# A change to a kernel

A Trainium2 kernel in raw Bass. Each change is traced through the code before it is run; then its result is given, and at the end why.

## The inputs

The reference program's inputs, by name, type and shape:

~~~text
x: float32 [32, 512, 512]
ctx_1024: float32 [32, 512, 512]
L0_xattn_q_norm_g: float32 [512]
L0_xattn_q_norm_b: float32 [512]
L0_xattn_kv_norm_g: float32 [512]
L0_xattn_kv_norm_b: float32 [512]
L0_xattn_Wq: float32 [512, 512]
L0_xattn_Wk: float32 [512, 512]
L0_xattn_Wv: float32 [512, 512]
L0_xattn_Wo: float32 [512, 512]
L0_xattn_bo: float32 [512]
~~~

## The kernel

This version passes the check below.

~~~python
from contextlib import ExitStack
import concourse.bass as bass
from concourse import mybir
ALU = mybir.AluOpType
ACT = mybir.ActivationFunctionType
AX_X = mybir.AxisListType.X
AX_XY = mybir.AxisListType.XY
F32 = mybir.dt.float32
F32R = mybir.dt.float32r
P = 128
D = 512
NC = D // P
HEADS = 16
DH = D // HEADS
NZ = D // DH
HU = P // DH
NU = HEADS // HU
KROWS = 3 * DH
SROW = KROWS
SHIFTS = P - SROW
SCALE = float(DH) ** -0.5
EPS = 1e-5
PARTS = 3
OVER_BATCH = ("v", "o", "gelu", "res_add", "store", "res", "load", "ln", "la", "lv", "norm", "x", "first_res")
ORDER = {
    "pe": (
        "v*3 q*2 st*2 q k*2 st*2 k st*2 s z pv st*2 s v st v s st v st*2 o s o s*2 st*2 o s*2 o st*2 pv s*2 o s o "
        "s o s*2 o*2 s*2 pv*2 m",
        "o*2 q o st q st k q st k*2 st s*2 x st*2 s pv z st s st x s st x st pv s st s st x s st s st x st s st "
        "pv s x s*3 x s*2 pv m",
        "x q*3 st*2 k st z st*2 k st*2 k st*2 s*2 pv s st s st s st s st s st s st s st pv s*2 pv s*5 pv m",
        "k*3 q st q st*2 q st*2 v st v st*2 pv s st s st s st*2 z st s st s v s st*2 s pv s*2 pv s*2 v s*2 v s*2 "
        "v s pv m",
    ),
    "act": (
        "v st*2 q st*2 k st*5 split st v st*2 norm st*2 gelu*2 st norm st gelu mh mx*4",
        "gelu st norm q st norm st*2 k x norm st*4 x*2 st*4 x st*2 norm x norm*2 x st*2 x mh x mx*4 split",
        "q st*9 k st*5 split st*2 mh mx*4",
        "st k st*7 q st*6 v st*2 v mh split mx*4",
    ),
    "dve": (
        "q ln la k zt s zr zb lv cn ln*2 s la*2 s ln s*2 lv s lv la s ln s*3 lv s*6 md ln ml la",
        "lv ln la q ln la s lv*2 la k s*2 x zt s lv zr s x*2 s*2 zb s*2 x s x s*6 x md x ml cn",
        "x q zt zr zb cn s*8 k s*8 md ml",
        "k s q s*2 zt s zr s*3 zb s*9 md cn ml",
    ),
    "pool": (
        "ln split ln res_add add res_add add ln add ln res_add ln add*3",
        "ln*2 add*2 ln add*4 split",
        "add*3 split add*3 res_add",
        "add*6 split",
    ),
    "sp": (
        "load*8 store rq res rk store",
        "rq rk",
        "res store rk rq first_res",
        "store rq first_res rk",
    ),
}
def items(engine):
    orders = [order.split() for order in ORDER[engine]]
    early = sum(int(t.partition("*")[2] or 1) for t in orders[NU - 1] if t.partition("*")[0] == "v")
    steps, of_batch = [], {"v": early}
    for s, order in enumerate(orders):
        of_step, step = {}, []
        if s == NU - 1:
            of_batch["v"] = 0
        for token in order:
            kind, _, times = token.partition("*")
            for _i in range(int(times or 1)):
                count = of_batch if kind in OVER_BATCH else of_step
                i = count.get(kind, 0)
                count[kind] = i + 1
                if kind in ("st", "s"):
                    step.append((kind, i // NC, i % NC))
                elif engine == "pe" and kind in ("q", "k", "v", "o"):
                    step.append((kind, i // PARTS, i % PARTS))
                else:
                    step.append((kind, i, 0))
        steps.append(step)
    return steps
PLAN = {engine: items(engine) for engine in ORDER}
for _n in range(2 * NC):
    for _s in range(NU):
        if ("x", _n, 0) in PLAN["pe"][_s]:
            assert _s > 1 or PLAN["pe"][_s].index(("x", _n, 0)) > PLAN["pe"][1].index(
                ("q" if _n < NC else "k", 0, PARTS - 1))
AFTER_ST = []
for _s in range(NU):
    _last = PLAN["pe"][_s].index(("st", NC - 1, HU - 1))
    AFTER_ST.append(next(_n for _kind, _n, _part in PLAN["pe"][_s][_last:] if _kind == "pv"))
GEN = []
GEN_AT = {}
for _s in range(NU):
    for _kind, _n, _part in PLAN["pe"][_s]:
        if _part == 0 and _kind in ("v", "o", "x"):
            GEN_AT[(_kind, _n)] = len(GEN)
            GEN.append((_kind, {"v": _s // (NU - 1), "o": -1, "x": 1}[_kind], _n, 2 * NC if _kind == "x" else NC))
        if _part == 0 and _kind in ("q", "k", "m", "z"):
            _off = _s + {"q": 2, "k": 2, "m": 1, "z": -1}[_kind]
            GEN_AT[(_kind, _off % NU)] = len(GEN)
            GEN.append((_kind, _off // NU, _off % NU, NU))
assert len(GEN) % 2 == 0
def build(nc, x, ctx_in, q_g, q_b, kv_g, kv_b, wq, wk, wv, wo, bo, out):
    B = x.shape[0]
    with ExitStack() as es:
        def sb(name, shape, dt=F32):
            return es.enter_context(nc.sbuf_tensor(name, shape, dt))
        def ps(name):
            return es.enter_context(nc.psum_tensor(name, [P, D], F32))
        def sem(name):
            return es.enter_context(nc.semaphore(name))
        w_hl = {n: sb(f"w_{n}", [P, 2, NC, D], F32R) for n in "qkvo"}
        q_stack = sb("q_stack", [P, 2, HU, D], F32R)
        k_stack = sb("k_stack", [P, 2, HU, D], F32R)
        q_nat = sb("q_nat", [P, 2, D], F32R)
        k_nat = sb("k_nat", [P, 2, D], F32R)
        xt = {"x": sb("xT", [P, 2, NC, D], F32R), "c": sb("cT", [P, 2, NC, D], F32R)}
        v_sb = sb("v_sb", [P, NC, D])
        probs = sb("probs", [P, NC, HU, D])
        ctx_hl = sb("ctx_hl", [P, 2, NU, D], F32R)
        ctx_n = sb("ctx_n", [P, D])
        tok = sb("tok", [P, 2 * NC, D])
        res = sb("res", [P, 2, D])
        act_out = sb("act_out", [P, D])
        bias_rows = sb("bias_rows", [P, D], F32R)
        bias_pick = sb("bias_pick", [P, P], F32R)
        z_inv = sb("z_inv", [P, NZ])
        ident = sb("ident", [P, P])
        ones = sb("ones", [P, DH])
        maxes = sb("maxes", [P, 2, P])
        max_cut = sb("max_cut", [P, P], F32R)
        max_hl = sb("max_hl", [P, P], F32R)
        cut_sign = sb("cut_sign", [P, 1])
        low_row = sb("low_row", [P, 1])
        chunk_mask = sb("chunk_mask", [P, NC])
        head_mask = sb("head_mask", [P, HU])
        stats = sb("stats", [P, 8, 6])
        moments = sb("moments", [P, 8, 2])
        neg_shift = sb("neg_shift", [P, 8])
        var_eps = sb("var_eps", [P, 8])
        neg_mean = sb("neg_mean", [P, 8])
        spare = sb("spare", [P, 8])
        rstd = sb("rstd", [P, 8])
        minus_half = sb("minus_half", [P, 1])
        bias_q = sb("bias_q", [P, NU])
        bias_k = sb("bias_k", [P, NU])
        bias_nat = sb("bias_nat", [P, 3, NU])
        norm_cols = sb("norm_cols", [P, 4, NC])
        score = [ps(f"score{i}") for i in range(NC)]
        ctx_ps = [ps(f"ctx{i}") for i in range(2)]
        gen = [ps(f"gen{i}") for i in range(2)]
        full = {k: sem(f"{k}_in_psum") for k in "vomzxqk"}
        free = {k: sem(f"{k}_out_of_psum") for k in "vomzxqk"}
        st_full = sem("st_full")
        s_full = sem("s_full")
        exp_done = sem("exp_done")
        max_done = sem("max_done")
        pv_done = sem("pv_done")
        q_hi = sem("q_hi")
        k_hi = sem("k_hi")
        x_hi = sem("x_hi")
        max_cut_done = sem("max_cut_done")
        max_copied = sem("max_copied")
        shift_rows = sem("shift_rows")
        mask_made = sem("mask_made")
        stack_used = sem("stack_used")
        q_stacked = sem("q_stacked")
        k_stacked = sem("k_stacked")
        pool_added = sem("pool_added")
        ctx_read = sem("ctx_read")
        ctx_hi = sem("ctx_hi")
        ctx_split = sem("ctx_split")
        res_loaded = [sem(f"res_loaded{i}") for i in range(2)]
        act_out_free = sem("act_out_free")
        stored = [sem(f"stored{i}") for i in range(2)]
        tile_loaded = [sem(f"tile_loaded{i}") for i in range(8)]
        ln_stats = sem("ln_stats")
        ln_aggr = sem("ln_aggr")
        ln_var = sem("ln_var")
        ln_rstd = sem("ln_rstd")
        ln_done = sem("ln_done")
        ln_shift = sem("ln_shift")
        z_inverted = sem("z_inverted")
        z_spread = sem("z_spread")
        consts = sem("consts")
        w_loaded = sem("w_loaded")
        cols_loaded = sem("cols_loaded")
        bias_mm = sem("bias_mm")
        bias_cols = sem("bias_cols")
        bias_placed = sem("bias_placed")
        bo_mm = sem("bo_mm")
        bo_row = sem("bo_row")
        bo_hi = sem("bo_hi")
        bo_lo = sem("bo_lo")
        bo_placed = sem("bo_placed")
        w_scaled = sem("w_scaled")
        w_hi = sem("w_hi")
        w_ready = sem("w_ready")
        x_v = x.rearrange("b (i p) d -> (b i) p d", p=P)
        c_v = ctx_in.rearrange("b (i p) d -> (b i) p d", p=P)
        out_v = out.rearrange("b (i p) d -> (b i) p d", p=P)
        def known(b):
            return isinstance(b, int)
        def raw(ap):
            return ap.bitcast(F32)
        def valid(b):
            return not known(b) or 0 <= b < B
        def wait(eng, s, value):
            assert known(value) or value.min_val > 0
            if not known(value) or value > 0:
                eng.wait_ge(s, value)
        def unit(b, s, off):
            return b + (s + off) // NU, (s + off) % NU
        def gen_at(kind, n):
            return gen[GEN_AT[(kind, n)] % 2]
        def gen_bank(eng, b, kind, n):
            back = GEN_AT[(kind, n)] - 2
            while back > -3 * len(GEN):
                kind2, off, n2, per = GEN[back % len(GEN)]
                b2 = b + off + back // len(GEN)
                if valid(b2):
                    wait(eng, free[kind2], b2 * per + n2 + 1)
                    break
                back -= 2
            return gen_at(kind, n)
        def by_head(name, ap):
            return ap.rearrange("p (u j d) -> p u j d", j=HU, d=DH) if name in "qk" else ap
        def by_dim(name, ap):
            return ap.rearrange("p (u d j) -> p u j d", j=HU, d=DH) if name in "qk" else ap
        def all_batches(eng, batch):
            batch(-1)
            batch(0)
            with eng.Fori(1, B - 1) as b:
                batch(b)
            batch(B - 1)
            batch(B)
        block = es.enter_context(nc.Block())
        @block.sync
        def _(sp):
            for n, w in enumerate((wo, wq, wk, wv)):
                sp.dma_start(probs[:, n], w.rearrange("(c p) n -> p c n", p=P)).then_inc(w_loaded, 16)
            sp.wait_ge(bias_cols, 3)
            for n, dst in enumerate((bias_q, bias_k)):
                for j in range(HU):
                    sp.dma_start(dst[j:P - HU + j + 1:HU, :],
                                 bias_nat[DH * j:DH * (j + 1), n, :]).then_inc(bias_placed, 16)
            sp.wait_ge(bo_lo, 1)
            sp.wait_ge(consts, 11)
            for part in range(2):
                sp.dma_start(raw(bias_rows[part:part + 1, :]), raw(k_nat[0:1, part, :])).then_inc(bo_placed, 16)
            def load_tile(b, i):
                if valid(b - 1):
                    wait(sp, full["x"], 8 * (b - 1) + i + 1)
                src = x_v[NC * b + i] if i < NC else c_v[NC * b + i - NC]
                sp.dma_start(tok[:, i, :], src).then_inc(tile_loaded[i], 16)
            def load_residual(b, i):
                sp.dma_start(res[:, i % 2, :], x_v[NC * b + i]).then_inc(res_loaded[i % 2], 16)
            def restack(u, nat, stack, parts, done):
                for third, part in enumerate(parts):
                    sp.dma_start(raw(stack[DH * third:DH * (third + 1), u % 2, :, :]),
                                 raw(nat[:, part, :])).then_inc(done, 16)
            def batch(b):
                for s in range(NU):
                    b1, u1 = unit(b, s, 1)
                    b2, u2 = unit(b, s, 2)
                    for kind, n, part in PLAN["sp"][s]:
                        if kind == "load" and valid(b + 1):
                            load_tile(b + 1, n)
                        if kind in ("rq", "rk") and valid(b2):
                            which = kind[1]
                            wait(sp, free[which], NU * b2 + u2 + 1)
                            wait(sp, stack_used, NU * b2 + u2 + 1)
                            if which == "q":
                                restack(u2, q_nat, q_stack, (0, 0, 1), q_stacked)
                            else:
                                restack(u2, k_nat, k_stack, (0, 1, 0), k_stacked)
                        if kind == "res" and valid(b - 1):
                            wait(sp, stored[n], 16 * (2 * (b - 1) + 1))
                            load_residual(b - 1, 2 + n)
                        if kind == "first_res" and valid(b):
                            wait(sp, stored[n], 16 * (2 * b))
                            load_residual(b, n)
                        if kind == "store" and valid(b - 1):
                            wait(sp, act_out_free, 4 * (b - 1) + n + 2)
                            sp.dma_start(out_v[NC * (b - 1) + n], res[:, n % 2, :]).then_inc(stored[n % 2], 16)
            all_batches(sp, batch)
            for i in range(2):
                sp.wait_ge(stored[i], 16 * 2 * B)
        @block.gpsimd
        def _(pool):
            pool.memset(ident[:], 0.0).then_inc(consts, 1)
            pool.memset(ones[:], 1.0).then_inc(consts, 1)
            pool.memset(minus_half[:], -0.5).then_inc(consts, 1)
            pool.memset(raw(bias_rows[:]), 0.0).then_inc(consts, 1)
            pool.memset(raw(bias_pick[:]), 0.0).then_inc(consts, 1)
            pool.memset(low_row[:], 0.0).then_inc(consts, 1)
            pool.memset(act_out[:], 0.0).then_inc(act_out_free, 1)
            pool.wait_ge(consts, 6)
            pool.wait_ge(act_out_free, 1)
            pool.memset(cut_sign[:], 1.0).then_inc(consts, 1)
            pool.memset(raw(bias_pick[0:2, :]), 1.0).then_inc(consts, 1)
            pool.wait_ge(consts, 8)
            pool.affine_select(out=ident[:], in_=ident[:], compare_op=ALU.not_equal, fill=1.0, base=0,
                               pattern=[[-1, P]], channel_multiplier=1).then_inc(consts, 1)
            pool.wait_ge(consts, 9)
            pool.affine_select(out=cut_sign[:], in_=cut_sign[:], compare_op=ALU.is_ge, fill=-1.0,
                               base=SROW + SHIFTS // 2 - 1, pattern=[[0, 1]], channel_multiplier=-1).then_inc(consts, 1)
            pool.wait_ge(consts, 10)
            pool.affine_select(out=low_row[:], in_=low_row[:], compare_op=ALU.is_ge, fill=1.0,
                               base=SROW + SHIFTS // 2 - 1, pattern=[[0, 1]], channel_multiplier=-1).then_inc(consts, 1)
            def add(t, n):
                c, half = n // 2, n % 2
                heads = slice(HU // 2 * half, HU // 2 * (half + 1))
                wait(pool, exp_done, 16 * t + HU * (c + 1) + 2 * (half + 1))
                wait(pool, pv_done, 4 * t + c + 2)
                if c > 0:
                    wait(pool, pool_added, 6 * t + n - 1)
                pool.tensor_tensor(probs[:, c + 1, heads], probs[:, c + 1, heads], probs[:, c, heads],
                                   ALU.add).then_inc(pool_added, 1)
            def batch(b):
                for s in range(NU):
                    bp, up = unit(b, s, -1)
                    for kind, n, part in PLAN["pool"][s]:
                        if kind == "add" and valid(b):
                            add(NU * b + s, n)
                        if kind == "ln" and valid(b + 1):
                            k = 8 * (b + 1) + n
                            wait(pool, ln_var, k + 1)
                            wait(pool, ln_done, k - 7)
                            pool.tensor_tensor(rstd[:, n:n + 1], var_eps[:, n:n + 1], minus_half[:],
                                               ALU.pow).then_inc(ln_rstd, 1)
                            wait(pool, ln_rstd, k + 1)
                            pool.tensor_tensor(neg_shift[:, n:n + 1], neg_mean[:, n:n + 1], rstd[:, n:n + 1],
                                               ALU.mult).then_inc(ln_shift, 1)
                        if kind == "res_add" and valid(b - 1):
                            wait(pool, free["o"], 4 * (b - 1) + n + 1)
                            wait(pool, res_loaded[n % 2], 16 * (2 * (b - 1) + n // 2 + 1))
                            pool.tensor_tensor(res[:, n % 2], res[:, n % 2], act_out[:], ALU.add).then_inc(act_out_free, 1)
                        if kind == "split" and valid(bp):
                            wait(pool, ctx_hi, NU * bp + up + 1)
                            pool.tensor_tensor(ctx_hl[:, 1, up], ctx_n[:], raw(ctx_hl[:, 0, up]),
                                               ALU.subtract).then_inc(ctx_split, 1)
            all_batches(pool, batch)
        @block.scalar
        def _(act):
            for n, col in enumerate((q_g, q_b, kv_g, kv_b)):
                act.dma_start(norm_cols[:, n, :], col.rearrange("(c p) -> p c", p=P),
                              allow_slow_non_contiguous=True).then_inc(cols_loaded, 16)
            act.dma_start(ctx_n[0:1, :], bo.rearrange("(a n) -> a n", a=1)).then_inc(cols_loaded, 16)
            act.wait_ge(w_loaded, 16 * 4)
            for n, name in enumerate("oqkv"):
                for c in range(NC):
                    if n > 0:
                        act.wait_ge(w_scaled, NC * (n - 1) + c + 1)
                    act.activation(by_dim(name, w_hl[name][:, 0, c, :]), by_head(name, probs[:, n, c, :]),
                                   ACT.Identity).then_inc(w_hi, 1)
            act.wait_ge(bo_row, 1)
            act.activation(k_nat[0:1, 0, :], ctx_n[0:1, :], ACT.Identity).then_inc(bo_hi, 1)
            act.wait_ge(bo_placed, 32)
            act.wait_ge(bias_placed, 16 * 2 * HU)
            act.wait_ge(mask_made, 1)
            def batch(b):
                for s in range(NU):
                    t = NU * b + s
                    b1, u1 = unit(b, s, 1)
                    b2, u2 = unit(b, s, 2)
                    bp, up = unit(b, s, -1)
                    for kind, n, part in PLAN["act"][s]:
                        if kind == "st" and valid(b):
                            if n < 3 and part % 2 == 0:
                                wait(act, pool_added, 6 * (t - 1) + 2 * n + part // 2 + 1)
                            if n == 3 and part == 0:
                                wait(act, full["z"], t)
                            i = HU * n + part
                            wait(act, st_full, 16 * t + i + 1)
                            act.activation(probs[:, n, part, :], score[i % 2][:], ACT.Exp,
                                           scale=SCALE).then_inc(exp_done, 1)
                        if kind == "split" and valid(bp):
                            wait(act, ctx_read, NU * bp + up + 1)
                            if up == 0:
                                wait(act, full["o"], NC * b)
                            act.activation(ctx_hl[:, 0, up, :], ctx_n[:], ACT.Identity).then_inc(ctx_hi, 1)
                        bv = b + (s == NU - 1)
                        if kind == "v" and valid(bv):
                            wait(act, full["v"], 4 * bv + n + 1)
                            wait(act, pv_done, 16 * (bv - 1) + 12 + n + 1)
                            act.activation(v_sb[:, n, :], gen_at("v", n)[:], ACT.Identity).then_inc(free["v"], 1)
                        if kind == "gelu" and valid(b - 1):
                            wait(act, full["o"], 4 * (b - 1) + n + 1)
                            wait(act, act_out_free, 4 * (b - 1) + n + 1)
                            act.activation(act_out[:], gen_at("o", n)[:], ACT.Gelu).then_inc(free["o"], 1)
                        if kind == "norm" and valid(b + 1):
                            tile = tok[:, n, :]
                            wait(act, ln_shift, 8 * (b + 1) + n + 1)
                            act.activation(tile, tile, ACT.Identity, bias=neg_shift[:, n:n + 1],
                                           scale=rstd[:, n:n + 1]).then_inc(ln_done, 1)
                        if kind == "x" and valid(b + 1):
                            wait(act, full["x"], 8 * (b + 1) + n + 1)
                            act.activation(xt["x" if n < NC else "c"][:, 0, :, P * (n % NC):P * (n % NC + 1)],
                                           gen_at("x", n)[:].rearrange("p (c n) -> p c n", c=NC),
                                           ACT.Identity).then_inc(x_hi, 1)
                        if kind == "q" and valid(b2):
                            wait(act, full["q"], NU * b2 + u2 + 1)
                            wait(act, q_stacked, 48 * (NU * b2 + u2))
                            act.activation(q_nat[:, 0, :], gen_at("q", u2)[:], ACT.Identity,
                                           bias=bias_q[:, u2:u2 + 1]).then_inc(q_hi, 1)
                        if kind == "k" and valid(b2):
                            wait(act, full["k"], NU * b2 + u2 + 1)
                            wait(act, k_stacked, 48 * (NU * b2 + u2))
                            act.activation(k_nat[:, 0, :], gen_at("k", u2)[:], ACT.Identity,
                                           bias=bias_k[:, u2:u2 + 1]).then_inc(k_hi, 1)
                        if kind == "mh" and valid(b1):
                            wait(act, full["m"], NU * b1 + u1 + 1)
                            wait(act, free["m"], NU * b1 + u1)
                            act.activation(max_cut[SROW:P, :], gen_at("m", u1)[SROW:P, 0:P], ACT.Identity,
                                           scale=cut_sign[SROW:P, 0:1]).then_inc(max_cut_done, 1)
                        if kind == "mx" and valid(b1):
                            wait(act, free["m"], NU * b1 + u1 + 1)
                            act.activation(q_stack[SROW:P, u1 % 2, :, P * n:P * (n + 1)],
                                           raw(max_hl[SROW:P, :]).unsqueeze(1).to_broadcast([SHIFTS, HU, P]),
                                           ACT.Identity, scale=chunk_mask[SROW:P, n:n + 1]).then_inc(shift_rows, 1)
            all_batches(act, batch)
        @block.vector
        def _(dve):
            dve.memset(maxes[:], 0.0)
            dve.memset(z_inv[:], 1.0).then_inc(stack_used, 2)
            dve.wait_ge(consts, 11)
            dve.tensor_reduce(chunk_mask[:], ident[:].rearrange("p (g c) -> p c g", c=NC), AX_X,
                              ALU.add).then_inc(mask_made, 1)
            dve.tensor_reduce(head_mask[:], ident[:].rearrange("p (g h c) -> p h g c", h=HU, c=NC), AX_XY,
                              ALU.add).then_inc(mask_made, 1)
            dve.wait_ge(mask_made, 2)
            for slot in range(2):
                dve.tensor_copy(k_stack[SROW:P, slot, :, :],
                                head_mask[SROW:P, :].unsqueeze(2).to_broadcast([SHIFTS, HU, D])).then_inc(mask_made, 1)
            dve.wait_ge(mask_made, 4)
            dve.wait_ge(cols_loaded, 16 * 5)
            dve.wait_ge(w_loaded, 16 * 4)
            def low_weights(n, name):
                for c in range(NC):
                    dve.wait_ge(w_hi, NC * n + c + 1)
                    dve.tensor_tensor(by_dim(name, w_hl[name][:, 1, c, :]), by_head(name, probs[:, n, c, :]),
                                      by_dim(name, raw(w_hl[name][:, 0, c, :])), ALU.subtract).then_inc(w_ready, 1)
            low_weights(0, "o")
            for n, (name, gain) in enumerate((("q", 0), ("k", 2), ("v", 2))):
                dve.wait_ge(bias_mm, n + 1)
                dve.tensor_copy(bias_nat[:, n, :], score[n][:, 0:NU]).then_inc(bias_cols, 1)
                for c in range(NC):
                    w = probs[:, n + 1, c, :]
                    dve.tensor_scalar(w, w, norm_cols[:, gain, c:c + 1], None, ALU.mult).then_inc(w_scaled, 1)
                low_weights(n + 1, name)
            dve.wait_ge(bo_mm, 1)
            dve.tensor_tensor(ctx_n[0:1, :], score[3][0:1, :], ctx_n[0:1, :], ALU.add).then_inc(bo_row, 1)
            dve.wait_ge(bo_hi, 1)
            dve.tensor_tensor(k_nat[0:1, 1, :], ctx_n[0:1, :], raw(k_nat[0:1, 0, :]), ALU.subtract).then_inc(bo_lo, 1)
            dve.wait_ge(bias_placed, 16 * 2 * HU)
            def low_part(dst, psum, hi, done, bias=None):
                if bias is None:
                    dve.tensor_tensor(dst, psum, raw(hi), ALU.subtract).then_inc(done, 1)
                else:
                    dve.scalar_tensor_tensor(out=dst, in0=psum, scalar=bias, in1=raw(hi), op0=ALU.add,
                                             op1=ALU.subtract).then_inc(done, 1)
            def batch(b):
                for s in range(NU):
                    b1, u1 = unit(b, s, 1)
                    b2, u2 = unit(b, s, 2)
                    bp, up = unit(b, s, -1)
                    t1, t2, tp = NU * b1 + u1, NU * b2 + u2, NU * bp + up
                    for kind, n, part in PLAN["dve"][s]:
                        if kind == "s" and valid(b1):
                            i = NC * n + part
                            if i == 0:
                                wait(dve, full["m"], t1 - 1)
                            wait(dve, s_full, 16 * t1 + i + 1)
                            dve.tensor_reduce(maxes[:, u1 % 2, SROW + i:SROW + i + 1], score[2 + i % 2][:], AX_X, ALU.max,
                                              negate=True).then_inc(max_done, 1)
                        if kind == "zt" and valid(bp):
                            wait(dve, full["z"], tp + 1)
                            wait(dve, ctx_split, tp)
                            dve.transpose(ctx_n[:], gen_at("z", up)[:]).then_inc(free["z"], 1)
                        if kind == "zr" and valid(bp):
                            wait(dve, free["z"], tp + 1)
                            dve.reciprocal(z_inv[:], ctx_n[:].rearrange("p (b c) -> p b c", c=DH)[:, :, 0]).then_inc(z_inverted, 1)
                        if kind == "zb" and valid(bp):
                            wait(dve, z_inverted, tp + 1)
                            dve.transpose(ctx_n[:].rearrange("p (b c) -> p b c", c=DH),
                                          z_inv[:].unsqueeze(2).to_broadcast([P, NZ, DH])).then_inc(z_spread, 1)
                        if kind == "cn" and valid(bp):
                            wait(dve, z_spread, tp + 1)
                            wait(dve, pv_done, 4 * tp + 4)
                            dve.tensor_tensor(ctx_n[:], ctx_ps[up % 2][:], ctx_n[:], ALU.mult).then_inc(ctx_read, 1)
                        if kind == "ln" and valid(b + 1):
                            wait(dve, tile_loaded[n], 16 * (b + 2))
                            dve.bn_stats(stats[:, n, :], tok[:, n, :]).then_inc(ln_stats, 1)
                        if kind == "la" and valid(b + 1):
                            k = 8 * (b + 1) + n
                            wait(dve, ln_stats, k + 1)
                            wait(dve, ln_shift, k - 7)
                            dve.memset(spare[:, n:n + 1], 0.0)
                            dve.bn_aggr(moments[:, n, :], stats[:, n, :]).then_inc(ln_aggr, 1)
                        if kind == "lv" and valid(b + 1):
                            k = 8 * (b + 1) + n
                            wait(dve, ln_aggr, k + 1)
                            wait(dve, ln_rstd, k - 7)
                            dve.tensor_scalar(var_eps[:, n:n + 1], moments[:, n, 1:2], EPS, None, ALU.add)
                            dve.tensor_scalar(neg_mean[:, n:n + 1], moments[:, n, 0:1], -1.0, None,
                                              ALU.mult).then_inc(ln_var, 1)
                        if kind == "x" and valid(b + 1):
                            src = xt["x" if n < NC else "c"]
                            cols = slice(P * (n % NC), P * (n % NC + 1))
                            wait(dve, x_hi, 8 * (b + 1) + n + 1)
                            low_part(src[:, 1, :, cols], gen_at("x", n)[:].rearrange("p (c n) -> p c n", c=NC),
                                     src[:, 0, :, cols], free["x"])
                        if kind == "q" and valid(b2):
                            wait(dve, q_hi, t2 + 1)
                            low_part(q_nat[:, 1, :], gen_at("q", u2)[:], q_nat[:, 0, :], free["q"],
                                     bias_q[:, u2:u2 + 1])
                        if kind == "k" and valid(b2):
                            wait(dve, k_hi, t2 + 1)
                            low_part(k_nat[:, 1, :], gen_at("k", u2)[:], k_nat[:, 0, :], free["k"],
                                     bias_k[:, u2:u2 + 1])
                        if kind == "md" and valid(b1):
                            wait(dve, max_done, 16 * (t1 + 1))
                            dve.tensor_reduce(maxes[:, u1 % 2, SROW + SHIFTS // 2:P],
                                              maxes[:, u1 % 2, SROW:SROW + SHIFTS // 2].unsqueeze(2), AX_X,
                                              ALU.max).then_inc(max_copied, 1)
                        if kind == "ml" and valid(b1):
                            wait(dve, max_cut_done, t1 + 1)
                            wait(dve, shift_rows, NC * t1)
                            dve.scalar_tensor_tensor(out=max_hl[SROW:P, :], in0=gen_at("m", u1)[SROW:P, 0:P],
                                                     scalar=low_row[SROW:P, 0:1], in1=raw(max_cut[SROW:P, :]),
                                                     op0=ALU.mult, op1=ALU.add).then_inc(free["m"], 1)
            all_batches(dve, batch)
        @block.tensor
        def _(pe):
            pe.wait_ge(consts, 11)
            pe.wait_ge(cols_loaded, 16 * 5)
            pe.wait_ge(w_loaded, 16 * 4)
            for n, shift in enumerate((1, 3, 3)):
                for u in range(NU):
                    for c in range(NC):
                        mm = pe.matmul(score[n][:, u:u + 1], probs[:, n + 1, c, P * u:P * (u + 1)],
                                       norm_cols[:, shift, c:c + 1], start=(c == 0), stop=(c == NC - 1))
                mm.then_inc(bias_mm, 1)
            pe.wait_ge(bias_cols, 3)
            for u in range(NU):
                mm = pe.matmul(score[3][0:1, :], bias_nat[:, 2, u:u + 1], probs[:, 0, u, :], start=(u == 0),
                               stop=(u == NU - 1))
            mm.then_inc(bo_mm, 1)
            pe.wait_ge(w_ready, 16)
            pe.wait_ge(bo_placed, 32)
            def product(bank, stationary, moving, part, closed=True):
                hs, hm = ((0, 0), (0, 1), (1, 0))[part]
                for c in range(NC):
                    mm = pe.matmul(bank[:, :], stationary(hs, c), moving(hm, c), start=(part == 0 and c == 0),
                                   stop=(closed and part == PARTS - 1 and c == NC - 1))
                return mm
            def batch(b):
                for s in range(NU):
                    b1, u1 = unit(b, s, 1)
                    b2, u2 = unit(b, s, 2)
                    bp, up = unit(b, s, -1)
                    t, t1, t2, tp = NU * b + s, NU * b1 + u1, NU * b2 + u2, NU * bp + up
                    for kind, n, part in PLAN["pe"][s]:
                        if kind == "st" and valid(b):
                            i = HU * n + part
                            if i == 0:
                                wait(pe, shift_rows, NC * (t + 1))
                            wait(pe, exp_done, 16 * t + i - 1)
                            pe.matmul(score[i % 2][:, :], k_stack[:, s % 2, part, P * n:P * (n + 1)],
                                      q_stack[:, s % 2, part, :], start=True, stop=True).then_inc(st_full, 1)
                        if kind == "s" and valid(b1):
                            i = NC * n + part
                            if i == 0:
                                wait(pe, q_stacked, 48 * (t1 + 1))
                                wait(pe, k_stacked, 48 * (t1 + 1))
                            wait(pe, max_done, 16 * t1 + i - 1)
                            pe.matmul(score[2 + i % 2][:, :], q_stack[0:KROWS, u1 % 2, n, P * part:P * (part + 1)],
                                      k_stack[0:KROWS, u1 % 2, n, :], start=True, stop=True).then_inc(s_full, 1)
                        if kind == "pv" and valid(b):
                            wait(pe, exp_done, 16 * t + 4 * n + 4)
                            if n == 0:
                                wait(pe, ctx_read, t - 1)
                            if s == 0:
                                wait(pe, free["v"], 4 * b + n + 1)
                            for j in range(HU):
                                lo = P * s + DH * j
                                mm = pe.matmul(ctx_ps[s % 2][DH * j:DH * (j + 1), :], v_sb[:, n, lo:lo + DH],
                                               probs[:, n, j, :], start=(n == 0), stop=(n == NC - 1))
                                if n == AFTER_ST[s] and j == 0:
                                    mm.then_inc(stack_used, 1)
                            mm.then_inc(pv_done, 1)
                        if kind == "z" and valid(bp):
                            bank = gen_bank(pe, b, "z", up)
                            wait(pe, pool_added, 6 * tp + 6)
                            for j in range(HU):
                                mm = pe.matmul(bank[DH * j:DH * (j + 1), :], ones[:], probs[:, 3, j, :], start=True,
                                               stop=True)
                            mm.then_inc(full["z"], 1)
                        bv = b + (s == NU - 1)
                        if kind == "v" and valid(bv):
                            bank = gen_bank(pe, b, "v", n) if part == 0 else gen_at("v", n)
                            if s == NU - 1 and n == 0 and part == 0:
                                wait(pe, free["x"], 8 * (bv + 1))
                            mm = product(bank, lambda h, c: xt["c"][:, h, c, P * n:P * (n + 1)],
                                         lambda h, c: w_hl["v"][:, h, c, :], part)
                            if part == PARTS - 1:
                                mm.then_inc(full["v"], 1)
                        if kind == "o" and valid(b - 1):
                            if n == 0 and part == 0:
                                wait(pe, ctx_split, NU * b)
                            bank = gen_bank(pe, b, "o", n) if part == 0 else gen_at("o", n)
                            product(bank, lambda h, c: ctx_hl[:, h, c, P * n:P * (n + 1)],
                                    lambda h, c: w_hl["o"][:, h, c, :], part, closed=False)
                            if part == PARTS - 1:
                                pe.matmul(bank[:, :], bias_pick[:, :], bias_rows[:, :],
                                          start=False, stop=True).then_inc(full["o"], 1)
                        if kind == "x" and valid(b + 1):
                            bank = gen_bank(pe, b, "x", n)
                            wait(pe, ln_done, 8 * (b + 1) + n + 1)
                            for c in range(NC):
                                mm = pe.matmul(bank[:, P * c:P * (c + 1)],
                                               tok[:, n, P * c:P * (c + 1)], ident[:], start=True,
                                               stop=True, is_transpose=True)
                            mm.then_inc(full["x"], 1)
                        if kind in ("q", "k") and valid(b2):
                            bank = gen_bank(pe, b, kind, u2) if part == 0 else gen_at(kind, u2)
                            if part == 0 and u2 == 0:
                                wait(pe, free["x"], 8 * b2 + (NC if kind == "q" else 2 * NC))
                            src = xt["x" if kind == "q" else "c"]
                            mm = product(bank, lambda h, c: w_hl[kind][:, h, c, P * u2:P * (u2 + 1)],
                                         lambda h, c: src[:, h, c, :], part)
                            if part == PARTS - 1:
                                mm.then_inc(full[kind], 1)
                        if kind == "m" and valid(b1):
                            bank = gen_bank(pe, b, "m", u1)
                            wait(pe, max_copied, t1 + 1)
                            pe.matmul(bank[:, 0:P],
                                      maxes[:, u1 % 2, :], ident[:], start=True, stop=True,
                                      is_transpose=True).then_inc(full["m"], 1)
            all_batches(pe, batch)
_INS = ["x", "ctx_1024", "L0_xattn_q_norm_g", "L0_xattn_q_norm_b", "L0_xattn_kv_norm_g", "L0_xattn_kv_norm_b",
        "L0_xattn_Wq", "L0_xattn_Wk", "L0_xattn_Wv", "L0_xattn_Wo", "L0_xattn_bo"]
def kernel(**inputs):
    import numpy as np
    import concourse.bacc as bacc
    from concourse.bass_utils import run_bass_kernel_spmd
    nc = bacc.Bacc("TRN2", target_bir_lowering=False, num_devices=1, dynamic_dma_scratch_size=1024)
    arrays, args = {}, []
    for name in _INS:
        a = np.ascontiguousarray(inputs[name])
        arrays[f"in_{name}"] = a
        args.append(nc.dram_tensor(f"in_{name}", a.shape, mybir.dt.from_np(a.dtype), kind="ExternalInput").ap())
    shape = arrays["in_x"].shape
    args.append(nc.dram_tensor("out_0", shape, F32, kind="ExternalOutput").ap())
    build(nc, *args)
    r = run_bass_kernel_spmd(nc, [arrays], core_ids=[0])
    return r.results[0]["out_0"]
~~~

## The check

Each version is built for the chip and then run in the instruction-level simulator with its race detector on. The run must end, and the outputs must be finite and agree with the reference within bounds. A version can fail by a data race, a semaphore race, a deadlock, NaN or inf, wrong values, a read of memory that it has not written, or a refusal by the build. The simulator fills memory that was never written with NaN and refuses most reads of bytes that still belong to an earlier tile.

## Change 1, to the kernel above

~~~diff
--- before.py
+++ after.py
@@ -146,6 +146,7 @@
         bias_q = sb("bias_q", [P, NU])
         bias_k = sb("bias_k", [P, NU])
         bias_nat = sb("bias_nat", [P, 3, NU])
+        norm_rows = sb("norm_rows", [4 * NC, P])
         norm_cols = sb("norm_cols", [P, 4, NC])
         score = [ps(f"score{i}") for i in range(NC)]
         ctx_ps = [ps(f"ctx{i}") for i in range(2)]
@@ -184,17 +185,19 @@
         z_inverted = sem("z_inverted")
         z_spread = sem("z_spread")
         consts = sem("consts")
-        w_loaded = sem("w_loaded")
+        w_loaded = {n: sem(f"w_{n}_loaded") for n in "qkvo"}
         cols_loaded = sem("cols_loaded")
         bias_mm = sem("bias_mm")
         bias_cols = sem("bias_cols")
         bias_placed = sem("bias_placed")
+        bo_loaded = sem("bo_loaded")
         bo_mm = sem("bo_mm")
         bo_row = sem("bo_row")
         bo_hi = sem("bo_hi")
         bo_lo = sem("bo_lo")
         bo_placed = sem("bo_placed")
-        w_scaled = sem("w_scaled")
+        cols_mm = sem("cols_mm")
+        cols_ready = sem("cols_ready")
         w_hi = sem("w_hi")
         w_ready = sem("w_ready")
         x_v = x.rearrange("b (i p) d -> (b i) p d", p=P)
@@ -238,17 +241,19 @@
         block = es.enter_context(nc.Block())
         @block.sync
         def _(sp):
-            for n, w in enumerate((wo, wq, wk, wv)):
-                sp.dma_start(probs[:, n], w.rearrange("(c p) n -> p c n", p=P)).then_inc(w_loaded, 16)
-            sp.wait_ge(bias_cols, 3)
-            for n, dst in enumerate((bias_q, bias_k)):
-                for j in range(HU):
-                    sp.dma_start(dst[j:P - HU + j + 1:HU, :],
-                                 bias_nat[DH * j:DH * (j + 1), n, :]).then_inc(bias_placed, 16)
-            sp.wait_ge(bo_lo, 1)
-            sp.wait_ge(consts, 11)
-            for part in range(2):
-                sp.dma_start(raw(bias_rows[part:part + 1, :]), raw(k_nat[0:1, part, :])).then_inc(bo_placed, 16)
+            def prepare(b, s):
+                if (b, s) == (-1, 1):
+                    for n, (name, w) in enumerate((("q", wq), ("k", wk), ("v", wv), ("o", wo))):
+                        sp.dma_start(probs[:, n], w.rearrange("(c p) n -> p c n", p=P)).then_inc(w_loaded[name], 16)
+                if (b, s) == (-1, 2):
+                    sp.wait_ge(bias_cols, 2)
+                    for n, dst in enumerate((bias_q, bias_k)):
+                        for j in range(HU):
+                            sp.dma_start(dst[j:P - HU + j + 1:HU, :],
+                                         bias_nat[DH * j:DH * (j + 1), n, :]).then_inc(bias_placed, 16)
+                if (b, s) == (0, 2):
+                    sp.wait_ge(bo_lo, 1)
+                    sp.dma_start(raw(bias_rows[1:2, :]), act_out[0:1, :]).then_inc(bo_placed, 16)
             def load_tile(b, i):
                 if valid(b - 1):
                     wait(sp, full["x"], 8 * (b - 1) + i + 1)
@@ -265,6 +270,8 @@
                     b1, u1 = unit(b, s, 1)
                     b2, u2 = unit(b, s, 2)
                     for kind, n, part in PLAN["sp"][s]:
+                        if kind == "rq" and known(b):
+                            prepare(b, s)
                         if kind == "load" and valid(b + 1):
                             load_tile(b + 1, n)
                         if kind in ("rq", "rk") and valid(b2):
@@ -345,21 +352,27 @@
         @block.scalar
         def _(act):
             for n, col in enumerate((q_g, q_b, kv_g, kv_b)):
-                act.dma_start(norm_cols[:, n, :], col.rearrange("(c p) -> p c", p=P),
-                              allow_slow_non_contiguous=True).then_inc(cols_loaded, 16)
-            act.dma_start(ctx_n[0:1, :], bo.rearrange("(a n) -> a n", a=1)).then_inc(cols_loaded, 16)
-            act.wait_ge(w_loaded, 16 * 4)
-            for n, name in enumerate("oqkv"):
+                act.dma_start(norm_rows[NC * n:NC * (n + 1), :],
+                              col.rearrange("(c p) -> c p", p=P)).then_inc(cols_loaded, 16)
+            act.dma_start(ctx_n[0:1, :], bo.rearrange("(a n) -> a n", a=1)).then_inc(bo_loaded, 16)
+            def high_weights(n, name, gain):
+                act.wait_ge(w_loaded[name], 16)
                 for c in range(NC):
-                    if n > 0:
-                        act.wait_ge(w_scaled, NC * (n - 1) + c + 1)
-                    act.activation(by_dim(name, w_hl[name][:, 0, c, :]), by_head(name, probs[:, n, c, :]),
-                                   ACT.Identity).then_inc(w_hi, 1)
-            act.wait_ge(bo_row, 1)
-            act.activation(k_nat[0:1, 0, :], ctx_n[0:1, :], ACT.Identity).then_inc(bo_hi, 1)
-            act.wait_ge(bo_placed, 32)
-            act.wait_ge(bias_placed, 16 * 2 * HU)
-            act.wait_ge(mask_made, 1)
+                    act.activation(by_dim(name, w_hl[name][:, 0, c, :]), by_head(name, probs[:, n, c, :]), ACT.Identity,
+                                   scale=1.0 if gain is None else norm_cols[:, gain, c:c + 1]).then_inc(w_hi, 1)
+            def prepare(b, s):
+                if (b, s) == (-1, 2):
+                    act.wait_ge(cols_ready, 1)
+                    high_weights(0, "q", 0)
+                    high_weights(1, "k", 2)
+                    act.wait_ge(bias_placed, 16 * 2 * HU)
+                    act.wait_ge(mask_made, 4)
+                    high_weights(2, "v", 2)
+                if (b, s) == (-1, 3):
+                    high_weights(3, "o", None)
+                if (b, s) == (0, 0):
+                    act.wait_ge(bo_row, 1)
+                    act.activation(bias_rows[0:1, :], ctx_n[0:1, :], ACT.Identity).then_inc(bo_hi, 1)
             def batch(b):
                 for s in range(NU):
                     t = NU * b + s
@@ -367,6 +380,8 @@
                     b2, u2 = unit(b, s, 2)
                     bp, up = unit(b, s, -1)
                     for kind, n, part in PLAN["act"][s]:
+                        if kind == "q" and known(b):
+                            prepare(b, s)
                         if kind == "st" and valid(b):
                             if n < 3 and part % 2 == 0:
                                 wait(act, pool_added, 6 * (t - 1) + 2 * n + part // 2 + 1)
@@ -435,26 +450,48 @@
                 dve.tensor_copy(k_stack[SROW:P, slot, :, :],
                                 head_mask[SROW:P, :].unsqueeze(2).to_broadcast([SHIFTS, HU, D])).then_inc(mask_made, 1)
             dve.wait_ge(mask_made, 4)
-            dve.wait_ge(cols_loaded, 16 * 5)
-            dve.wait_ge(w_loaded, 16 * 4)
-            def low_weights(n, name):
+            dve.wait_ge(cols_mm, 1)
+            dve.tensor_copy(norm_cols[:], score[3][:, 0:4 * NC].rearrange("p (n c) -> p n c", c=NC)).then_inc(cols_ready, 1)
+            def low_weights(n, name, gain):
                 for c in range(NC):
                     dve.wait_ge(w_hi, NC * n + c + 1)
-                    dve.tensor_tensor(by_dim(name, w_hl[name][:, 1, c, :]), by_head(name, probs[:, n, c, :]),
-                                      by_dim(name, raw(w_hl[name][:, 0, c, :])), ALU.subtract).then_inc(w_ready, 1)
-            low_weights(0, "o")
-            for n, (name, gain) in enumerate((("q", 0), ("k", 2), ("v", 2))):
+                    if gain is None:
+                        dve.tensor_tensor(w_hl[name][:, 1, c, :], probs[:, n, c, :], raw(w_hl[name][:, 0, c, :]),
+                                          ALU.subtract).then_inc(w_ready, 1)
+                        continue
+                    for u in range(NU):
+                        cols = slice(P * u, P * (u + 1))
+                        dst, high = w_hl[name][:, 1, c, cols], raw(w_hl[name][:, 0, c, cols])
+                        src = probs[:, n, c, cols]
+                        if name in "qk":
+                            dst, high = (ap.rearrange("p (d j) -> p j d", j=HU) for ap in (dst, high))
+                            src = src.rearrange("p (j d) -> p j d", d=DH)
+                        low = dve.scalar_tensor_tensor(out=dst, in0=src, scalar=norm_cols[:, gain, c:c + 1], in1=high,
+                                                      op0=ALU.mult, op1=ALU.subtract)
+                    low.then_inc(w_ready, 1)
+            def bias_column(n, bank):
                 dve.wait_ge(bias_mm, n + 1)
-                dve.tensor_copy(bias_nat[:, n, :], score[n][:, 0:NU]).then_inc(bias_cols, 1)
-                for c in range(NC):
-                    w = probs[:, n + 1, c, :]
-                    dve.tensor_scalar(w, w, norm_cols[:, gain, c:c + 1], None, ALU.mult).then_inc(w_scaled, 1)
-                low_weights(n + 1, name)
-            dve.wait_ge(bo_mm, 1)
-            dve.tensor_tensor(ctx_n[0:1, :], score[3][0:1, :], ctx_n[0:1, :], ALU.add).then_inc(bo_row, 1)
-            dve.wait_ge(bo_hi, 1)
-            dve.tensor_tensor(k_nat[0:1, 1, :], ctx_n[0:1, :], raw(k_nat[0:1, 0, :]), ALU.subtract).then_inc(bo_lo, 1)
-            dve.wait_ge(bias_placed, 16 * 2 * HU)
+                dve.tensor_copy(bias_nat[:, n, :], bank[:, 0:NU]).then_inc(bias_cols, 1)
+            def prepare(b, s):
+                if (b, s) == (-1, 2):
+                    dve.wait_ge(cols_ready, 1)
+                    low_weights(0, "q", 0)
+                    bias_column(0, score[0])
+                    low_weights(1, "k", 2)
+                    bias_column(1, score[1])
+                    dve.wait_ge(bias_placed, 16 * 2 * HU)
+                if (b, s) == (-1, 3):
+                    bias_column(2, ctx_ps[1])
+                    low_weights(2, "v", 2)
+                if (b, s) == (0, 0):
+                    dve.wait_ge(bo_mm, 1)
+                    dve.wait_ge(bo_loaded, 16)
+                    dve.tensor_tensor(ctx_n[0:1, :], ctx_ps[0][0:1, :], ctx_n[0:1, :], ALU.add).then_inc(bo_row, 1)
+                    low_weights(3, "o", None)
+                    dve.wait_ge(bo_hi, 1)
+                    dve.wait_ge(act_out_free, 1)
+                    dve.tensor_tensor(act_out[0:1, :].bitcast(F32R), ctx_n[0:1, :], raw(bias_rows[0:1, :]),
+                                      ALU.subtract).then_inc(bo_lo, 1)
             def low_part(dst, psum, hi, done, bias=None):
                 if bias is None:
                     dve.tensor_tensor(dst, psum, raw(hi), ALU.subtract).then_inc(done, 1)
@@ -468,6 +505,8 @@
                     bp, up = unit(b, s, -1)
                     t1, t2, tp = NU * b1 + u1, NU * b2 + u2, NU * bp + up
                     for kind, n, part in PLAN["dve"][s]:
+                        if kind == "q" and known(b):
+                            prepare(b, s)
                         if kind == "s" and valid(b1):
                             i = NC * n + part
                             if i == 0:
@@ -535,21 +574,38 @@
         @block.tensor
         def _(pe):
             pe.wait_ge(consts, 11)
-            pe.wait_ge(cols_loaded, 16 * 5)
-            pe.wait_ge(w_loaded, 16 * 4)
-            for n, shift in enumerate((1, 3, 3)):
+            pe.wait_ge(cols_loaded, 16 * 4)
+            pe.matmul(score[3][:, 0:4 * NC], norm_rows[:], ident[0:4 * NC, 0:4 * NC], start=True, stop=True,
+                      is_transpose=True).then_inc(cols_mm, 1)
+            def bias_product(n, name, shift, bank):
+                pe.wait_ge(w_loaded[name], 16)
                 for u in range(NU):
                     for c in range(NC):
-                        mm = pe.matmul(score[n][:, u:u + 1], probs[:, n + 1, c, P * u:P * (u + 1)],
+                        mm = pe.matmul(bank[:, u:u + 1], probs[:, n, c, P * u:P * (u + 1)],
                                        norm_cols[:, shift, c:c + 1], start=(c == 0), stop=(c == NC - 1))
                 mm.then_inc(bias_mm, 1)
-            pe.wait_ge(bias_cols, 3)
-            for u in range(NU):
-                mm = pe.matmul(score[3][0:1, :], bias_nat[:, 2, u:u + 1], probs[:, 0, u, :], start=(u == 0),
-                               stop=(u == NU - 1))
-            mm.then_inc(bo_mm, 1)
-            pe.wait_ge(w_ready, 16)
-            pe.wait_ge(bo_placed, 32)
+            def prepare(kind, b, s):
+                if (kind, b, s) == ("q", -1, 2):
+                    pe.wait_ge(cols_ready, 1)
+                    bias_product(0, "q", 1, score[0])
+                    bias_product(1, "k", 3, score[1])
+                    pe.wait_ge(w_ready, 8)
+                if (kind, b, s) == ("q", -1, 3):
+                    bias_product(2, "v", 3, ctx_ps[1])
+                    pe.wait_ge(bias_cols, 3)
+                    pe.wait_ge(w_loaded["o"], 16)
+                    for u in range(NU):
+                        mm = pe.matmul(ctx_ps[0][0:1, :], bias_nat[:, 2, u:u + 1], probs[:, 3, u, :], start=(u == 0),
+                                       stop=(u == NU - 1))
+                    mm.then_inc(bo_mm, 1)
+                if kind == "v" and b + s // (NU - 1) == 0:
+                    pe.wait_ge(w_ready, 12)
+                if (kind, b, s) == ("st", 0, 0):
+                    pe.wait_ge(bo_row, 1)
+                    pe.wait_ge(w_ready, 16)
+                if (kind, b, s) == ("q", 0, 3):
+                    pe.wait_ge(bo_hi, 1)
+                    pe.wait_ge(bo_placed, 16)
             def product(bank, stationary, moving, part, closed=True):
                 hs, hm = ((0, 0), (0, 1), (1, 0))[part]
                 for c in range(NC):
@@ -563,6 +619,8 @@
                     bp, up = unit(b, s, -1)
                     t, t1, t2, tp = NU * b + s, NU * b1 + u1, NU * b2 + u2, NU * bp + up
                     for kind, n, part in PLAN["pe"][s]:
+                        if kind in ("q", "v", "st") and (n, part) == (0, 0) and known(b):
+                            prepare(kind, b, s)
                         if kind == "st" and valid(b):
                             i = HU * n + part
                             if i == 0:
~~~

### Trace

1. Hunks, in order.
   - `norm_rows` [16, 128] is added in SBUF.
   - `w_loaded` becomes four semaphores; `bo_loaded`, `cols_mm` and `cols_ready` are new; `w_scaled` goes.
   - SP: weight loads, bias placement and the `bias_rows[1:2]` DMA move from the preamble into `prepare(b, s)`, called at an `rq` item.
   - ACT: columns load as rows; `high_weights` scales by `norm_cols`; it is called from `prepare` at a `q` item.
   - DVE: copies `score[3][:, 0:16]` to `norm_cols`; `low_weights` multiplies and subtracts; `bias_column` and the bo row move into `prepare` at `q`.
   - PE: transposes `norm_rows` into `score[3]`; bias products use `score[0]`, `score[1]`, `ctx_ps[1]`, and the bo product `ctx_ps[0]`; `prepare` runs at the first `q`, `v` or `st` item.

2. Space. Per partition the large tensors are: weights 65536, stacks 32768, naturals 8192, `xt` 32768, `v_sb` 8192, `probs` 32768, `ctx_hl` 16384, `ctx_n` 2048, `tok` 16384, `res` 4096, `act_out` 2048, `bias_rows` 2048. They total 223232 bytes. The middle ones (`bias_pick` 512, `z_inv` 64, `ident` 512, `ones` 128, `maxes` 1024, `max_cut` and `max_hl` 1024) add 3264, giving 226496. The small ones add 604, giving 227100, and `norm_rows` adds 512, giving 227612. The Trainium skill gives 224 KiB active on trn2, 229376 bytes; less the `dynamic_dma_scratch_size=1024` this leaves about 228,200. About 600 bytes remain, and even padding the small tensors to 32 bytes costs only 164.

3. Column path. PE waits `cols_loaded` 64, which is all four DMAs in full, so no partial count can satisfy it. The transpose takes [16, 128] with a 16 by 16 identity to [128, 16], fp32 in and out. DVE waits `cols_mm` 1 and copies column 4n + c to `norm_cols[:, n, c]`. ACT, DVE and PE wait `cols_ready` 1 before reading it. The next write to `score[3]` is an `s` matmul in step 3 of batch -1, behind PE's own `cols_ready` wait. Every link has its wait.

4. Operand shapes. `low_weights` for "q" and "k" runs per u over 128 columns: `dst` is viewed "(d j) -> j d", [128, 4, 32], and `src` "(j d)", also [128, 4, 32]. That matches the layout that `by_dim` gives ACT's high part. The activation scale is a [128, 1] column, which the skill lists for ScalarE. In `low_weights` only SBUF is read. Nothing here asks for a refusal.

5. Which items run in batch -1? `unit(-1, s, 2)` gives (-1, 2), (-1, 3), (0, 0), (0, 1) for s = 0 to 3, so q and k work starts at s = 2 with unit (0, 0). `known(-1)` is true, so `prepare` is traced there. On PE, step 2 is "x q*3 …": the last `x`, then `prepare("q", -1, 2)`. On ACT, step 2 begins with `q`, on DVE with `x q`.

6. First engines through step 2 of batch -1. SP did `load*8` in step 0. In step 1 its `rq` calls `prepare(-1, 1)` and issues the four weight loads; the restack itself is skipped because (-1, 3) is invalid. PE waits `cols_ready` and `w_loaded["q"]`, makes two bias products, and waits `w_ready` 8. ACT does q and k high parts, raising `w_hi` to 8, then `act.wait_ge(bias_placed, 16 * 2 * HU)`, which is 128. DVE does low q, `bias_column(0, score[0])`, low k, `bias_column(1, score[1])`, so `bias_cols` is 2 and `w_ready` is 8, then `dve.wait_ge(bias_placed, 16 * 2 * HU)`. Both now need eight placement DMAs from SP.

7. Does SP reach those DMAs? They are in `prepare(-1, 2)`, after `sp.wait_ge(bias_cols, 2)`, which step 6 satisfies. The call site is `if kind == "rq" and known(b): prepare(b, s)`. SP's order for s = 2 is "res store rk rq first_res". `res` and `store` need `valid(-2)` and do nothing. `rk` comes before `rq`.

8. The `rk` item at b = -1, s = 2: `valid(b2)` with b2 = 0 holds, u2 = 0. It runs `wait(sp, free[which], NU * b2 + u2 + 1)` with which = "k", so `free["k"]` must reach 1. `stack_used` 1 is met by DVE's initial increment of 2.

9. Who raises `free["k"]`? Only DVE's `low_part(k_nat[:, 1, :], …, free["k"], …)` at a `k` item. The first valid one is in step 2 of batch -1, whose order is "x q zt zr zb cn s*8 k s*8 md ml". The DVE stream is in order, and it stands in `prepare` at the earlier `q` item, on `bias_placed` 128. That `k` item additionally waits `k_hi` 1, from ACT, which stands on the same count.

10. Could `bias_placed` reach 128 otherwise? Its only increments are the eight SP DMAs of 16 in `prepare(-1, 2)`. Before the change these were in SP's preamble, ahead of every `rk`, so the cycle did not exist. Now SP `rk` waits on DVE `k`, DVE waits at `q` for `bias_placed`, and `bias_placed` waits on SP `rq` behind `rk`. No timing breaks it.

11. Remaining places. The bo row: DVE waits `bo_mm` and `bo_loaded` 16, adds, raises `bo_row`; ACT then writes `bias_rows[0:1, :]`. ACT had waited `mask_made` 4, which follows DVE's `consts` 11, so the memset of `bias_rows` is ordered. DVE's low row goes to `act_out[0:1]` behind `act_out_free` 1, and SP's copy at (0, 2) waits `bo_lo`. All of this lies beyond the point where the engines stop.

12. Before the stop, can a race appear? `probs` is first written by the weight DMAs and read under `w_loaded` or `w_hi`; `score[0]` and `score[1]` are read by DVE under `bias_mm`, and `st` is invalid in batch -1. `bias_nat` is read by SP only after `bias_cols`. No unordered pair shows on the way.

13. Weighing: one fault, certain on every schedule, met in batch -1 at step 2. SP should stop at `free["k"]` with ACT and DVE at `bias_placed`, and PE should then run out of freed banks or stacked operands. The forecast is a deadlock.

Verdict before the run: it deadlocks (chance of passing: 3 in 100).

### Result

The version deadlocked.

~~~text
DeadlockException: Deadlock detected!
simulate(): machine quiescent with 40 timeline(s) still parked — deadlock:
  core 0 I-1094: parked on SemWait { wait: SyncWait { sync_type: semaphore, id: 162, ant_name: Some("bias_placed"), wait_mode: sem_ge_imm, wait_value: Some(128), wait_reg: None }, receive_overhead_ns: 4 }
  core 0 I-2334: parked on SemWait { wait: SyncWait { sync_type: semaphore, id: 162, ant_name: Some("bias_placed"), wait_mode: sem_ge_imm, wait_value: Some(128), wait_reg: None }, receive_overhead_ns: 11 }
  core 0 I-3529: parked on SemWait { wait: SyncWait { sync_type: semaphore, id: 112, ant_name: Some("q_out_of_psum"), wait_mode: sem_ge_imm, wait_value: Some(1), wait_reg: None }, receive_overhead_ns: 29 }
~~~

## Trying a fix

Steps 7 to 10 found this cycle: ACT and DVE are the waits on `bias_placed` 128; `q_out_of_psum` 1 is PE's step 3 `k` bank. Same slip: DVE's step 3 `s` precedes its `q`, where `bias_cols` 3 is made for PE's `prepare`, ahead of every `s` matmul.

~~~diff
--- before.py
+++ after.py
@@ -271,5 +271,5 @@
                     b2, u2 = unit(b, s, 2)
                     for kind, n, part in PLAN["sp"][s]:
-                        if kind == "rq" and known(b):
+                        if kind == ("rk" if s == 2 else "rq") and known(b):
                             prepare(b, s)
                         if kind == "load" and valid(b + 1):
@@ -506,5 +506,5 @@
                     t1, t2, tp = NU * b1 + u1, NU * b2 + u2, NU * bp + up
                     for kind, n, part in PLAN["dve"][s]:
-                        if kind == "q" and known(b):
+                        if kind == ("k" if s == 3 else "q") and known(b):
                             prepare(b, s)
                         if kind == "s" and valid(b1):
~~~

SP now issues the eight placement DMAs before `rk`, needing only `bias_cols` 2. DVE copies the v bias before its first `s`; PE reaches that product after its `k` items, whose bank needs `free["q"]` 1 from step 2. ACT has `w_hi` at 12 by then. At (0, 0), `bo_row`, `w_ready` 16 and `bo_hi` follow without a cycle. No space or count changes. The risk is an unseen race or refusal in code never reached before. Chance of passing: 85 in 100.

The patched version passed the check.

The run confirms that both call-site edits together pass; the patched version was not run on a chip. It cures the deadlock rather than quieting the check. Neither hunk was run alone, so the DVE cycle rests on the code. Given up: DVE's step 3 `k` item in batch -1 now stands behind `bias_column(2, ctx_ps[1])` and the low v weights, and SP's `rk` at (0, 2) behind `bo_lo`. No further place needs mending.

## Why change 1 failed

The rule comes from the code: a queue's waits block all that stands behind them, so work that releases another queue must stand ahead of any item whose wait can be met only after that release. A chip would hang too (not run), since the waits are real semaphore waits. Before the change, placement stood in SP's preamble, ahead of every `rk`.

DVE's step 3 breaks the same rule, behind the first cycle. Its order begins "k s q". In batch -1 that `s` belongs to valid unit (0, 0) and waits for `s_full` 1. PE's step 3 has `s` only after its first `q`, whose `prepare` waits for `bias_cols` 3. The third increment comes from `bias_column(2, ctx_ps[1])`, which stood at DVE's `q`, behind that `s`. Before the change all three bias copies stood in DVE's preamble.

At `k`, the copy needs only `bias_mm` 3. PE reaches that product after its `k` items, whose bank DVE freed in step 2.

The trace in hindsight. The forecast of a deadlock was right. Steps 7 to 10 decided it and hold. Step 13 left PE's stop open, "freed banks or stacked operands"; the wait for `q_out_of_psum` 1 settles it as the bank. Its count of "one fault" fell short: the trace followed the queues only through step 2, and by the code a second certain cycle waits in step 3 of the same batch, between DVE's `s` and PE's `prepare`. The space sum of step 2 recounts to 227612 bytes, about 600 under the limit it takes. The races asked about in step 12 and the bo row in step 11 are settled for the check by the patched version, not for the chip.

To carry over. When preamble work moves into an item of a hand-written queue order, list the waits of every item ahead of the new call site, in each engine and each step, and follow each to its increment, checking that it does not depend on the moved work. Do not stop at the first cycle found.
